# A change to a kernel

A Trainium2 kernel in raw Bass. Each change is traced through the code before it is run; then its result is given, and at the end why.

## The inputs

The reference program's inputs, by name, type and shape:

~~~text
x: float32 [32, 64, 128]
ctx_1024: float32 [32, 64, 128]
L0_xattn_Wq: float32 [128, 128]
L0_xattn_bq: float32 [128]
L0_xattn_Wk: float32 [128, 128]
L0_xattn_bk: float32 [128]
L0_xattn_Wv: float32 [128, 128]
L0_xattn_bv: float32 [128]
L0_xattn_Wo: float32 [128, 128]
L0_xattn_bo: float32 [128]
L0_ffn_w_gate: float32 [128, 8]
L0_ffn_w_g: float32 [8, 128, 176]
L0_ffn_w_u: float32 [8, 128, 176]
L0_ffn_w_d: float32 [8, 176, 128]
L1_xattn_Wq: float32 [128, 128]
L1_xattn_bq: float32 [128]
L1_xattn_Wk: float32 [128, 128]
L1_xattn_bk: float32 [128]
L1_xattn_Wv: float32 [128, 128]
L1_xattn_bv: float32 [128]
L1_xattn_Wo: float32 [128, 128]
L1_xattn_bo: float32 [128]
L1_ffn_gate_w: float32 [128, 8]
L1_ffn_W1: float32 [8, 128, 512]
L1_ffn_b1: float32 [8, 512]
L1_ffn_W2: float32 [8, 512, 128]
L1_ffn_b2: float32 [8, 128]
~~~

## The kernel

This version passes the check below. Parts that the changes do not touch are left out, as marked.

~~~python
from contextlib import ExitStack
import numpy as np
import concourse.bass as bass
from concourse import mybir
F32 = mybir.dt.float32
F16 = mybir.dt.float16
BF16 = mybir.dt.bfloat16
U32 = mybir.dt.uint32
ALU = mybir.AluOpType
ACT = mybir.ActivationFunctionType
AX = mybir.AxisListType
P = 128
SEQ = 64
PER_TILE = P // SEQ
D = 128
HEADS = 16
HD = D // HEADS
PAIRS = HEADS // 2
QUADS = 4
QUAD = HEADS // QUADS
HALF = HEADS * SEQ // 2
VW = HD + 1
EXPERTS = 8
# ... lines 24 to 26 left out
STEPS0 = HID0 // P
STEPS1 = M1 // P
G = 4
EPS = 1e-5
WSCALE = 1024.0
ASCALE = 16.0
HI_ROW, LO_ROW, HI2_ROW = 0, 32, 64
def positive_wait(eng, sem, value):
    if not isinstance(value, int) or value > 0:
        eng.wait_ge(sem, value)
def build(nc, a, out):
    tokens = a["x"].shape[0] * a["x"].shape[1]
    TILES = tokens // P
    GROUPS = TILES // G
    GT = G * P
    with ExitStack() as ctx:
        def sb(name, shape, dt):
            return ctx.enter_context(nc.sbuf_tensor(name, shape, dt))
        def sems(names, suffix=""):
            return {n: ctx.enter_context(nc.semaphore(n + suffix)) for n in names.split()}
# ... lines 47 to 58 stand in the diff
        iota8 = sb("iota8", [P, EXPERTS], F32)
        expert_rows = sb("expert_rows", [P, HID0], F16)
        two_rows = sb("two_rows", [P, P], F16)
        w_raw = sb("w_raw", [P, 8, P], F32)
        wT = sb("wT", [P, 2, 8, P], F16)
# ... lines 64 to 68 left out
        bias_sum = sb("bias_sum", [33, 2, P], F32)
# ... lines 70 to 73 left out
        wq32 = sb("wq32", [P, 2, P], F32)
        identb = sb("identb", [P, P], BF16)
# ... lines 76 to 84 left out
        vals_flat = sb("vals", [P, 2 * TILES * PER_TILE * PAIRS * 2 * VW], F16)
        vals = vals_flat[:, :].rearrange("p (i t b a h v) -> p i t b a h v", i=2, t=TILES, b=PER_TILE, a=PAIRS, h=2)
        wg = sb("wg", [P, 2, HID0], F16)
        wu = sb("wu", [P, 2, HID0], F16)
# ... lines 89 to 110 left out
        p_f = carve([2, 4 * P], F32)
        mx = carve([2, HEADS], F32)
        m_cols = carve([2, P], BF16)
# ... lines 114 to 118 left out
        xT32 = carve([2, GT], F32)
# ... lines 120 to 123 left out
        act_f = carve([4, GT], F32)
        gated = carve([4, GT], F32)
        hid = carve([4, 2, GT], F16)
        combT = carve([tokens], F16)
# ... lines 128 to 133 stand in the diff
        top_f = carve([TILES, 2], F32)
        diff = carve([TILES], F32)
        prob = carve([TILES, 2], F32)
        one_hot = carve([2, TILES, EXPERTS], F32)
        comb = carve([TILES, EXPERTS], F32)
        comb16 = carve([TILES, P], F16)
# ... lines 140 to 153 stand in the diff
        w_out = [wg, wu, wd]
        chunks = [a["L1_ffn_W1"][e:e + 2].rearrange("e d f -> d e f") for e in range(0, EXPERTS, 2)]
        chunks += [a["L1_ffn_W2"][e:e + 2].rearrange("e (j p) d -> p (e j) d", p=P) for e in range(0, EXPERTS, 2)]
        CHUNK_STEPS = (2, 7, 12, 17)
        PIECE_STEPS = (1, 3, 5, 7, 9, 11)
        PIECES = len(PIECE_STEPS)
# ... lines 160 to 163 left out
        def alive(t):
            return not isinstance(t, int) or 0 <= t < TILES
        def value_parts(j, h2):
            rows = slice(64 * h2, 64 * h2 + 64)
            f = ps[rows, 4 + j % 2, :].rearrange("p (s a h v) -> p s a h v", s=4, h=2, v=HD)[:, :, :, h2, :]
            hi, lo = (vals[rows, c, 2 * j:2 * j + 2, :, :, h2, 0:HD].rearrange("p t b a v -> p (t b) a v") for c in range(2))
# ... lines 170 to 172 left out
        def _(sp):
# ... lines 174 to 227 left out
        def _(act):
            act.wait_ge(s["ones"], 1)
            for n, name in enumerate(["L0_xattn_bq", "L0_xattn_bk", "L0_xattn_bv", "L1_xattn_bq", "L1_xattn_bk", "L1_xattn_bv"]):
                act.dma_start(col_raw[N_B1 + n:N_B1 + n + 1, :], a[name].rearrange("(o p) -> o p", o=1)).then_inc(s["ld_k"], 16)
# ... lines 232 to 239 stand in the diff
                act.wait_ge(KV["k_ps"], n + 1)
                nc.scalar.activation(k_T[:, 0, g * GT:(g + 1) * GT], ps[:, 2 + g % 2, :], ACT.Identity,
                                     bias=bias16[:, 3 * l + 1:3 * l + 2]).then_inc(KV["k_hi"], 1)
            def values_high(l, j):
                act.wait_ge(KV["v_ps"], 2 * GROUPS * l + j + 1)
                for h2 in range(2):
                    hi, lo, f = value_parts(j, h2)
# ... lines 247 to 261 left out
            def attention(l):
                q = A
                def step(t):
# ... lines 265 to 282 left out
                    if alive(t + 2):
                        for h in range(2):
                            act.wait_ge(q["fold"], 2 * T + 5 + h)
                            positive_wait(act, q["p_ps"], 2 * T + 1 + h)
                            nc.scalar.activation(probs[:, t % 2, h * HALF:(h + 1) * HALF], ps[:, 2 * (t % 2) + h, :], ACT.Exp,
                                                 scale=float(HD) ** -0.5 / ASCALE ** 2).then_inc(q["ex"], 1)
                    if alive(t + 1):
                        positive_wait(act, q["p_lop"], T)
# ... lines 291 to 306 stand in the diff
                if l == 0:
                    act.wait_ge(q["ct_ps"], 2)
                    nc.scalar.activation(combT[:, tokens // 2:tokens], half_bank[7], ACT.Copy).then_inc(q["ct_a"], 1)
            def experts0():
                q = F[0]
                with act.Fori(0, GROUPS // 2) as i:
                    for k in range(2 * STEPS0 + 1):
                        n = 2 * STEPS0 * i + k
                        if k < 2 * STEPS0:
# ... lines 316 to 318 left out
                            nc.scalar.activation(act_f[:, k % 4, :], ps[:, k % 2, :], ACT.Silu,
                                                 scale=1 / WSCALE).then_inc(q["act"], 1)
# ... lines 321 to 331 left out
            def experts1():
                q = F[1]
                K = GROUPS * STEPS1
# ... lines 335 to 355 left out
            def context_high(g):
                act.wait_ge(s["ct_ps"], g + 1)
                nc.scalar.activation(ctx_T[:, 0, g * GT:(g + 1) * GT], ps[:, g % 2, :], ACT.Copy).then_inc(s["ct_hi"], 1)
            context_high(0)
            context_high(1)
            for g in range(GROUPS):
                keys_high(0, g)
                values_high(0, 2 * g)
                values_high(0, 2 * g + 1)
# ... lines 365 to 373 stand in the diff
            for g in range(GROUPS):
                keys_high(1, g)
                values_high(1, 2 * g)
                values_high(1, 2 * g + 1)
                if g == 0:
                    act.wait_ge(F[0]["res"], GROUPS + 1)
# ... lines 380 to 387 left out
        def _(pool):
# ... lines 389 to 393 left out
            def rstds(t, width, n, slot=0):
                pool.wait_ge(s["agg"], n + width)
                nc.gpsimd.tensor_tensor(mv[:, bass.ds(t, width), :], mv_now[:, slot:slot + width, :],
                                        zero_eps[:, :].unsqueeze(1).broadcast_to([P, width, 2]), ALU.add).then_inc(s["ag"], width)
                pool.wait_ge(s["ag"], n + width)
                nc.gpsimd.tensor_tensor(rstd[:, bass.ds(t, width)], mv[:, bass.ds(t, width), 1:2].rearrange("p a o -> p (a o)"),
                                        minus_half[:, 0:1].broadcast_to([P, width]), ALU.pow).then_inc(s["rs"], width)
            def queries_normalise(l, g):
                positive_wait(pool, KV["xt_ps"], GROUPS * l + g - 1)
                pool.wait_ge(s["rs"], 2 * l * TILES + G * (g + 1))
                for t in range(G * g, G * g + G):
                    nc.gpsimd.tensor_scalar(fx[:, g % 2, (t % G) * P:(t % G + 1) * P], x[:, t, :], mv[:, t, 0:1], rstd[:, t:t + 1],
                                            ALU.subtract, ALU.mult).then_inc(KV["xh"], 1)
            def attention(l):
# ... lines 408 to 427 stand in the diff
            q = F[0]
            with pool.Fori(0, GROUPS // 2) as i:
                for k in range(2 * STEPS0):
                    n = 2 * STEPS0 * i + k
                    pool.wait_ge(q["hi"], n + 1)
                    nc.gpsimd.tensor_tensor(hid[:, k % 4, 1, :], gated[:, k % 4, :], hid[:, k % 4, 0, :],
                                            ALU.subtract).then_inc(q["lo"], 1)
# ... lines 435 to 442 left out
        def _(dve):
            def carry_wait():
                nc.vector.tensor_copy(wait_carrier[:, 1:2], wait_carrier[:, 0:1])
            def spread(t, slot):
                nc.vector.bn_stats(stats[:, slot, :], x[:, t, :]).then_inc(s["st"], 1)
            def mean_var(slot):
                nc.vector.bn_aggr(mv_now[:, slot, :], stats[:, slot, :]).then_inc(s["agg"], 1)
            nc.vector.memset(col_raw[:, :], 0.0).then_inc(s["ones"], 1)
            nc.vector.memset(zero_eps[:, 0:1], 0.0)
            nc.vector.memset(wait_carrier[:, :], 0.0).then_inc(s["ones"], 1)
            nc.vector.memset(zero_eps[:, 1:2], EPS).then_inc(s["ones"], 1)
            nc.vector.memset(bias_rows[:, :, :], 0.0).then_inc(s["ones"], 1)
            nc.vector.memset(b2_rows[:, :], 0.0).then_inc(s["ones"], 1)
            dve.wait_ge(s["ones"], 5)
            nc.vector.memset(m_cols[:, 0, :], 0.0)
            nc.vector.memset(m_cols[:, 1, :], 0.0)
# ... lines 459 to 465 stand in the diff
                for l in range(2):
                    nc.vector.tensor_copy(bv_cols[:, l, 0, 0:64:32], bias16[:, 3 * l + 2:3 * l + 3].broadcast_to([P, 2])).then_inc(s["bv"], 1)
                dve.wait_ge(s["bv"], 2)
                for l in range(2):
                    nc.vector.tensor_tensor(bv_cols[:, l, 1, 0:64:32], bias16[:, 3 * l + 2:3 * l + 3].broadcast_to([P, 2]), bv_cols[:, l, 0, 0:64:32],
                                            ALU.subtract).then_inc(s["bv"], 1)
            def output_bias():
                dve.wait_ge(s["bo_ps"], 1)
                for r in (0, 32):
                    nc.vector.scalar_tensor_tensor(bias_sum[r:r + 1, :, :], bias_raw[r:r + 1, :, :], ASCALE ** 2,
                                                   ps[r:r + 1, 6, 0:2 * P].rearrange("p (l d) -> p l d", l=2), ALU.mult, ALU.add).then_inc(s["bo"], 1)
                dve.wait_ge(s["bo"], 2)
                nc.vector.tensor_copy(bias_rows[0:1, :, :], bias_sum[0:1, :, :]).then_inc(s["bo"], 1)
                nc.vector.tensor_copy(bias_hi[32:33, :, :], bias_sum[32:33, :, :]).then_inc(s["bo"], 1)
                dve.wait_ge(s["bo"], 4)
# ... lines 481 to 500 stand in the diff
                r = slice(HI2_ROW, HI2_ROW + EXPERTS)
                nc.vector.tensor_scalar(b2_hi[r, :], b2_raw[r, :], WSCALE, None, ALU.mult).then_inc(s["small_hi"], 1)
                for l in range(2):
                    nc.vector.tensor_scalar(gate_w[:, l, 0, :], gate_raw[:, l, :], WSCALE, None, ALU.mult).then_inc(s["small_hi"], 1)
                dve.wait_ge(s["small_hi"], 5)
                nc.vector.scalar_tensor_tensor(b2_rows[r, :], b2_raw[r, :], WSCALE, b2_hi[r, :], ALU.mult, ALU.subtract).then_inc(s["small_lo"], 1)
                for l in range(2):
                    nc.vector.scalar_tensor_tensor(gate_w[:, l, 1, :], gate_raw[:, l, :], WSCALE, gate_w[:, l, 0, :],
                                                   ALU.mult, ALU.subtract).then_inc(s["small_lo"], 1)
# ... lines 510 to 514 left out
            def values_low(l, j):
                for h2 in range(2):
                    dve.wait_ge(KV["v_hi"], 4 * GROUPS * l + 2 * j + h2 + 1)
                    hi, lo, f = value_parts(j, h2)
# ... lines 519 to 524 left out
            def attention(l):
# ... lines 526 to 528 left out
                def statistics(t):
                    dve.wait_ge(q["res"], TILES * l + t + 1)
                    positive_wait(dve, s["agg"], t + ((2 * l + 1) * TILES - 1))
                    spread(t, t % 2)
                    dve.wait_ge(s["st"], t + (2 * l + 1) * TILES + 1)
                    positive_wait(dve, s["ag"], t + ((2 * l + 1) * TILES - 1))
                    mean_var(t % 2)
# ... lines 536 to 541 stand in the diff
                        nc.vector.reciprocal(rden[:, u, :].rearrange("p (a h) -> p a h", h=2), o[:, :, 0, :, HD]).then_inc(q["rd"], 1)
                        dve.wait_ge(q["rd"], T)
                        positive_wait(dve, q["ot_ps"], T - 2)
                        for b in range(PER_TILE):
                            rows = slice(64 * b, 64 * b + 64)
                            nc.vector.tensor_tensor(
# ... lines 548 to 553 stand in the diff
                        nc.vector.tensor_tensor(pT[:, (t + 1) % 2, 1, 0:4, :].rearrange("p a b -> p (a b)"), ps[:, 4, :],
# ... lines 555 to 593 stand in the diff
            def chunk0_low(n):
                c, r = n // 2, slice(n % 2 * HID0 // 2, (n % 2 + 1) * HID0 // 2)
                dve.wait_ge(s["ch_hi"], n + 1)
                nc.vector.scalar_tensor_tensor(w_out[c][:, 1, r], w_stage0[c][:, r], WSCALE, w_out[c][:, 0, r],
# ... lines 598 to 607 stand in the diff
                nc.vector.tensor_copy(top_f, top_i[:, :, 0:2]).then_inc(q["idx"], 1)
                dve.wait_ge(q["idx"], TILES + 1)
                dve.wait_ge(s["cst"], 32)
                for c in range(2):
                    nc.vector.tensor_tensor(one_hot[:, c, :, :], iota8[:, :].unsqueeze(1).broadcast_to([P, TILES, EXPERTS]),
                                            top_f[:, :, c:c + 1].broadcast_to([P, TILES, EXPERTS]), ALU.is_equal).then_inc(q["oh"], 1)
                dve.wait_ge(q["ex"], 1)
                nc.vector.tensor_scalar(diff, prob[:, :, 1], 1.0, None, ALU.add).then_inc(q["pr"], 1)
# ... lines 616 to 618 left out
                nc.vector.tensor_tensor(prob[:, :, 1], prob[:, :, 1], prob[:, :, 0], ALU.mult).then_inc(q["pr"], 1)
# ... lines 620 to 625 left out
                nc.vector.tensor_tensor(comb, one_hot[:, 0, :, :], one_hot[:, 1, :, :], ALU.add).then_inc(q["cb"], 1)
                dve.wait_ge(q["cb"], 1)
                for col in (HI_ROW, HI2_ROW):
                    nc.vector.tensor_copy(comb16[:, :, col:col + EXPERTS], comb).then_inc(q["c16"], 1)
                dve.wait_ge(q["c16"], 2)
                nc.vector.tensor_tensor(comb16[:, :, LO_ROW:LO_ROW + EXPERTS], comb, comb16[:, :, HI_ROW:HI_ROW + EXPERTS],
                                        ALU.subtract).then_inc(q["c16"], 1)
                for h in range(1 + l):
# ... lines 634 to 662 stand in the diff
                with dve.Fori(0, GROUPS // 2) as i:
                    for k in range(2 * STEPS0):
                        n = 2 * STEPS0 * i + k
                        dve.wait_ge(q["act"], n + 1)
                        nc.vector.scalar_tensor_tensor(act_f[:, k % 4, :], ps[:, 2 + k % 2, :], 1 / WSCALE, act_f[:, k % 4, :],
                                                       ALU.mult, ALU.mult).then_inc(q["t1"], 1)
                        dve.wait_ge(q["t1"], n + 1)
                        if k >= 4:
                            dve.wait_ge(q["lo"], n - 3)
                        nc.vector.tensor_tensor(gated[:, k % 4, :], ps[:, 4 + k % 2, :], act_f[:, k % 4, :], ALU.mult).then_inc(q["gt"], 1)
# ... lines 673 to 700 left out
            def experts1():
# ... lines 702 to 708 left out
                nc.vector.tensor_scalar(comb, comb, 1 / WSCALE, None, ALU.mult).then_inc(q["cb"], 1)
                dve.wait_ge(q["cb"], 2)
                K = GROUPS * STEPS1
# ... lines 712 to 716 left out
                        nc.vector.tensor_tensor(hid[:, k % 4, 1, :], act_f[:, k % 4, :], hid[:, k % 4, 0, :], ALU.subtract).then_inc(q["lo"], 1)
# ... lines 718 to 730 left out
            def accumulate(e, g, done):
                q = F[1]
                dve.wait_ge(q["down"], STEPS1 * done)
                for t in range(G):
                    ins = nc.vector.scalar_tensor_tensor(x[:, G * g + t, :], ps[:, 4 + g % 2, t * P:(t + 1) * P],
                                                         comb[:, G * g + t, bass.ds(e, 1)], x[:, G * g + t, :], ALU.mult, ALU.add)
                ins.then_inc(q["res"], 1)
            def context_low(g):
                dve.wait_ge(s["ct_hi"], g + 1)
# ... lines 740 to 763 stand in the diff
            for g in range(GROUPS):
                keys_low(1, g)
# ... lines 766 to 774 left out
        def _(pe):
            def three(dst, lhs, rhs, start=True, stop=True, **kw):
                pe.matmul(dst, lhs[0], rhs[0], start=start, stop=False, **kw)
                pe.matmul(dst, lhs[0], rhs[1], start=False, stop=False, **kw)
                return pe.matmul(dst, lhs[1], rhs[0], start=False, stop=stop, **kw)
            pe.wait_ge(s["ids"], 16)
# ... lines 781 to 787 stand in the diff
                return wT[:, 0, n, :], wT[:, 1, n, :]
            def transpose_context(g):
                pe.wait_ge((s["ld_c0"], s["ld_c1"], s["ld_c2"], s["ld_c3"])[g], 16)
                positive_wait(pe, s["ct_lo"], g - 1)
                for n in range(G):
                    mm = pe.transpose(ps[:, g % 2, n * P:(n + 1) * P], ctx_raw[:, G * g + n, :], ident[:, :])
                mm.then_inc(s["ct_ps"], 1)
# ... lines 795 to 800 left out
            def project_values(l, j):
# ... lines 802 to 805 left out
                for n in range(4):
                    c = [ctx_T[:, i, (4 * j + n) * SEQ:(4 * j + n + 1) * SEQ] for i in range(2)]
                    for ci, wi in ((0, 0), (0, 1), (1, 0)):
                        for h2 in range(2):
                            mm = pe.matmul(ps[64 * h2:64 * h2 + 64, 4 + j % 2, n * P:(n + 1) * P], c[ci], wv[wi],
                                           start=(ci + wi == 0), stop=(ci == 1))
                mm.then_inc(KV["v_ps"], 1)
            def turn_queries(l, g):
# ... lines 814 to 816 left out
                for k in range(G):
                    mm = pe.transpose(ps[:, 6, k * P:(k + 1) * P], fx[:, g % 2, k * P:(k + 1) * P], ident[:, :])
# ... lines 819 to 824 left out
            def output_bias():
                pe.wait_ge(s["wt_lo"], 2)
                pe.wait_ge(s["bv"], 4)
                for l in range(2):
                    mm = three(ps[0:64, 6, l * P:(l + 1) * P], (bv_cols[:, l, 0, :], bv_cols[:, l, 1, :]), W(l, "o"))
                mm.then_inc(s["bo_ps"], 1)
            def attention(l):
# ... lines 832 to 835 left out
                def step(t):
                    T = TILES * l + t
                    if alive(t + 1):
                        for h in range(2):
                            pe.wait_ge(q["ex"], 2 * T + 3 + h)
                            positive_wait(pe, (q["p_lo"], q["p_f"])[h], T + 1)
                            for n in range(4):
# ... lines 843 to 848 stand in the diff
                        positive_wait(pe, q["res"], min(T - 1, TILES * (l + 1)))
                        pe.transpose(m_bank, m_cols[:, t % 2, :], identb[:, :]).then_inc(q["mt_ps"], 1)
                    if alive(t + 3):
                        v = (t + 3) % 2
                        if t + 3 < G:
                            pe.wait_ge(KV["kd0"], 16 * QUADS * QUAD * (l + 1))
# ... lines 855 to 858 left out
                    if alive(t - 1):
                        pe.wait_ge(q["on"], 2 * T)
                        pe.wait_ge(q["mt"], min(T + 3, TILES * (l + 1)))
                        positive_wait(pe, q["res"], T - 1)
                        pe.transpose(ps[:, 7, 0:P], o_n[:, (t - 1) % 2, :], ident[:, :]).then_inc(q["ot_ps"], 1)
                    if alive(t + 2):
                        v = t % 2
                        pe.wait_ge(q["mt"], T + 3)
                        for h in range(2):
# ... lines 868 to 873 stand in the diff
                    if alive(t - 1):
                        pe.wait_ge(q["ot_lo"], T)
                        dst = ps[:, 7, P:2 * P]
                        three(dst, (oT[:, (t - 1) % 2, 0, :], oT[:, (t - 1) % 2, 1, :]), W(l, "o"), stop=False)
                        pe.matmul(dst, two_rows[:, :], bias_rows[:, l, :], start=False, stop=True).then_inc(q["y_ps"], 1)
                    if alive(t):
                        pe.wait_ge(q["p_hi"], 2 * T + 2)
                        pe.wait_ge(q["p_lo"], T + 1)
                        pe.wait_ge(q["p_lop"], T + 1)
                        positive_wait(pe, q["on"], 2 * T)
                        if l == 0 and t == 0:
                            pe.wait_ge(s["bo"], 5)
                        for n in range(PAIRS):
                            w = PER_TILE * 2 * VW
# ... lines 888 to 897 stand in the diff
                        rows = slice(32 * n, 32 * n + 32)
                        qi, ki = ((0, 0), (0, 1), (1, 0))[i]
                        for b in range(PER_TILE):
                            tok = slice(P * t + SEQ * b, P * t + SEQ * b + SEQ)
                            mm = pe.matmul(ps[64 * b:64 * b + 64, 2 * v + n // 2, HALF // 2 * odd:HALF // 2 * (odd + 1)].rearrange("p (j k) -> p j k", j=QUAD),
                                           q_T[rows, qi, tok], keys[rows, ki, :, tok], start=(odd == 0 and i == 0), stop=False, skip_group_check=True)
# ... lines 904 to 939 stand in the diff
                    c = (t % 8) * P
                    mm = pe.transpose(half_bank[6 + t // 8][:, c:c + P], comb16[:, t, :], ident16[:, :])
                    if t % 8 == 7:
                        mm.then_inc(q["ct_ps"], 1)
            def down(dst, h, w, first, last):
                for t in range(G):
# ... lines 946 to 974 stand in the diff
                            down(ps[:, 6 + half, :], hid[:, j % 4, :, :],
                                 (wd[:, 0, f * P:(f + 1) * P], wd[:, 1, f * P:(f + 1) * P]), f == 0, f == STEPS0 - 1).then_inc(q["down"], 1)
            K1 = GROUPS * STEPS1
            LAG1 = 3
            def up(e, k, n):
                q = F[1]
                g, f = divmod(k, STEPS1)
# ... lines 982 to 990 left out
            def experts1():
                q = F[1]
                def output_biases(g):
                    if g >= 2:
                        pe.wait_ge(q["b2_r"], g - 1)
                    for t in range(G):
                        r = slice((G * g + t) * P, (G * g + t + 1) * P)
                        mm = pe.matmul(ps[:, 6 + g % 2, t * P:(t + 1) * P], combT[:, r], b2_rows[:, :], start=True, stop=True)
# ... lines 999 to 1023 left out
            for g in range(GROUPS):
                project_keys(0, g)
                project_values(0, 2 * g)
                project_values(0, 2 * g + 1)
# ... lines 1028 to 1039 stand in the diff
            for g in range(GROUPS):
                project_keys(1, g)
                project_values(1, 2 * g)
                project_values(1, 2 * g + 1)
                if g == 0:
                    pe.wait_ge(F[0]["res"], GROUPS + 1)
# ... lines 1046 to 1075 left out
~~~

## The check

Each version is built for the chip and then run in the instruction-level simulator with its race detector on. The run must end, and the outputs must be finite and agree with the reference within bounds. A version can fail by a data race, a semaphore race, a deadlock, NaN or inf, wrong values, a read of memory that it has not written, or a refusal by the build. The simulator fills memory that was never written with NaN and refuses most reads of bytes that still belong to an earlier tile.

## Change 1, to the kernel above

~~~diff
--- before.py
+++ after.py
@@ -47,12 +47,12 @@
         x = sb("x_res", [P, TILES, D], F32)
         mv = sb("mean_var", [P, TILES, 2], F32)
         rstd = sb("rstd", [P, TILES], F32)
-        mv_now = sb("mv_now", [P, G, 2], F32)
+        mv_now = sb("mv_now", [P, 2 * G, 2], F32)
         act_warm = sb("act_warm", [P, 2], F32)
         zero_eps = sb("zero_eps", [P, 2], F32)
         b1_now = sb("b1_now", [P, STEPS1], F32)
         minus_half = sb("minus_half", [P, 1], F32)
-        stats = sb("stats", [P, G, 6], F32)
+        stats = sb("stats", [P, 2 * G, 6], F32)
         wait_carrier = sb("wait_carrier", [P, 2], F32)
         ident = sb("ident", [P, P], F32)
         ident16 = sb("ident16", [P, P], F16)
@@ -128,6 +128,7 @@
         fx = carve([2, G * P], F32)
         xTa = carve([2, tokens], F16)
         k_T = xTa
+        rows_now = [fx[:, 0, :], fx[:, 1, :], xT32[:, 0, :], xT32[:, 1, :]]
         logits = carve([TILES, EXPERTS], F32)
         top_v = carve([TILES, 8], F32)
         top_i = carve([TILES, 8], F32).bitcast(U32)
@@ -140,14 +141,14 @@
         ps = ctx.enter_context(nc.psum_tensor("ps", [P, 8, 512], F32))
         half_bank = [ps[:, b, :].bitcast(F16) for b in range(8)]
         m_bank = ps[:, 7, 2 * P:2 * P + P // 2].bitcast(BF16)
-        xta_bank = (0, 1, 0, 1)
-        logit_bank = (3, 4)
-        NORMALISE, TRANSPOSE, HIGH, LOW, LOGITS, RANK = (11, 12, 15), (13, 14, 16), (13, 14, 16), (13, 14, 16), (14, 15, 16), (15, 16)
+        PARTS = ((0, 4), (4, 8), (8, 12), (12, 15), (15, 16))
+        part_bank = (0, 1, 2, 3, 5)
+        POOL_ROWS = 12
         s = sems("ld_x0 ld_x1 ld_x2 ld_x3 ld_c0 ld_c1 ld_c2 ld_c3 ld_w0 ld_w1 ld_k ld_s col_ps cols ids ones wt_ps wt_hi wt_lo ct_ps ct_hi ct_lo "
                  "small_hi small_lo zero st agg ag rs out_d ch0_in ch_in0 ch_in1 ch_hi ch_lo cst bv bo_ps bo")
         KV = sems("k_ps k_hi k_lo v_ps v_hi v_lo kd0 kd1 xh xt_ps xt q_ps q_hi q_lo", "_kv")
         A = sems("s_half s_ps mx mh ml mt_ps mt fold ex p_ps p_hi p_f p_lo p_lop o_ps rd on ot_ps ot_hi ot_lo y_ps res", "_a")
-        F = [sems("xh xt_ps xt_hi xt_lo lg_ps lg top idx ex pr oh cb c16 ct_ps ct_a ct_d "
+        F = [sems("xh xd xt_ps xt_hi xt_lo lg_ps lg top idx ex pr oh cb c16 ct_ps ct_a ct_d "
                   "up act hi lo down res " + ("t1 gt", "b1 b2_ps b2_r")[l], f"_f{l}") for l in range(2)]
         w_in = [a["L0_ffn_w_g"].rearrange("e d m -> d e m"), a["L0_ffn_w_u"].rearrange("e d m -> d e m"),
                 a["L0_ffn_w_d"].rearrange("e m d -> (e m) d").rearrange("(j p) d -> p j d", p=P)]
@@ -232,8 +233,8 @@
             act.dma_start(col_raw[0:N_B1, :], a["L1_ffn_b1"].rearrange("e (j p) -> (e j) p", p=P)).then_inc(s["ld_k"], 16)
             def weights_high(l):
                 act.wait_ge(s["wt_ps"], l + 1)
-                nc.scalar.activation(wq32[:, l, :], ps[:, 6 + l, 0:P], ACT.Copy, scale=ASCALE).then_inc(s["wt_hi"], 1)
-                nc.scalar.activation(wT[:, 0, 4 * l + 1:4 * l + 4, :], ps[:, 6 + l, P:4 * P].rearrange("p (a b) -> p a b", a=3),
+                nc.scalar.activation(wq32[:, l, :], ps[:, 6, 0:P], ACT.Copy, scale=ASCALE).then_inc(s["wt_hi"], 1)
+                nc.scalar.activation(wT[:, 0, 4 * l + 1:4 * l + 4, :], ps[:, 6, P:4 * P].rearrange("p (a b) -> p a b", a=3),
                                      ACT.Copy, scale=ASCALE).then_inc(s["wt_hi"], 1)
             def keys_high(l, g):
                 n = GROUPS * l + g
@@ -291,16 +292,21 @@
                         nc.scalar.activation(p_f[:, (t + 1) % 2, :], ps[:, 5, :], ACT.Copy).then_inc(q["p_f"], 1)
                     if l == 0 and t in PIECE_STEPS:
                         split_high(PIECE_STEPS.index(t))
-                    if t in HIGH:
-                        routing_high(F[l], HIGH.index(t))
+                    if t == TILES - 3:
+                        routing_high(F[l], 0)
+                        routing_high(F[l], 1)
+                    if t == TILES - 2:
+                        routing_high(F[l], 2)
                 for t in range(-3, TILES + 1):
                     step(t)
-            def routing_high(q, g):
-                act.wait_ge(q["xt_ps"], g + 1)
-                nc.scalar.activation(xTa[:, 0, g * GT:(g + 1) * GT], ps[:, xta_bank[g], :], ACT.Copy).then_inc(q["xt_hi"], 1)
+            def routing_high(q, p):
+                t0, t1 = PARTS[p]
+                act.wait_ge(q["xt_ps"], p + 1)
+                nc.scalar.activation(xTa[:, 0, t0 * P:t1 * P], ps[:, part_bank[p], 0:(t1 - t0) * P], ACT.Copy).then_inc(q["xt_hi"], 1)
             def routing(l):
                 q = F[l]
-                routing_high(q, GROUPS - 1)
+                routing_high(q, 3)
+                routing_high(q, 4)
                 act.wait_ge(q["pr"], 1)
                 nc.scalar.activation(prob[:, :, 1], diff, ACT.Exp).then_inc(q["ex"], 1)
                 nc.scalar.activation(act_warm[:, l:l + 1], minus_half[:, :], (ACT.Silu, ACT.Gelu)[l])
@@ -365,9 +371,8 @@
                 turned_queries(0, g)
                 if g + 2 < GROUPS:
                     context_high(g + 2)
-                if g == 1:
-                    weights_high(1)
                 queries_high(0, g)
+            weights_high(1)
             attention(0)
             routing(0)
             experts0()
@@ -408,20 +413,35 @@
                 q = A
                 def step(t):
                     T = TILES * l + t
+                    if alive(t - 2):
+                        j = t - 2
+                        rstds(j, 1, j + (2 * l + 1) * TILES, j % 2)
+                        if j < POOL_ROWS:
+                            pool.wait_ge(s["rs"], j + (2 * l + 1) * TILES + 1)
+                            nc.gpsimd.tensor_scalar(rows_now[j // G][:, j % G * P:(j % G + 1) * P], x[:, j, :], mv[:, j, 0:1], rstd[:, j:j + 1],
+                                                    ALU.subtract, ALU.mult).then_inc(F[l]["xh"], 1)
+                    if alive(t + 3):
+                        v = (t + 3) % 2
+                        pool.wait_ge(q["mx"], 2 * T + 8)
+                        positive_wait(pool, q["mt_ps"], T + 2)
+                        m4 = mx[:, v, :].rearrange("p (n j) -> p n j", n=QUADS)
+                        m_hi, m_lo = (m_cols[:, v, :].rearrange("p (n c j) -> p n c j", n=QUADS, j=QUAD)[:, :, c, :] for c in range(2))
+                        nc.gpsimd.tensor_copy(m_hi, m4).then_inc(q["mh"], 1)
+                        pool.wait_ge(q["mh"], T + 4)
+                        nc.gpsimd.tensor_tensor(m_lo, m4, m_hi, ALU.subtract).then_inc(q["ml"], 1)
                     if alive(t + 1):
                         pool.wait_ge(q["p_f"], T + 2)
                         pool.wait_ge(q["p_hi"], 2 * T + 4)
                         positive_wait(pool, q["o_ps"], T)
                         nc.gpsimd.tensor_tensor(pT[:, (t + 1) % 2, 1, 4:8, :].rearrange("p a b -> p (a b)"), p_f[:, (t + 1) % 2, :],
                                                 pT[:, (t + 1) % 2, 0, 4:8, :].rearrange("p a b -> p (a b)"), ALU.subtract).then_inc(q["p_lop"], 1)
-                    if alive(t - 2):
-                        rstds(t - 2, 1, t + ((2 * l + 1) * TILES - 2), t % 2)
+                pool.wait_ge(KV["q_ps"], GROUPS * (l + 1))
                 for t in range(-3, TILES + 2):
                     step(t)
             pool.wait_ge(s["zero"], 4)
             pool.wait_ge(s["ones"], 2)
             for g in range(GROUPS):
-                rstds(G * g, G, G * g)
+                rstds(G * g, G, G * g, g % 2 * G)
                 queries_normalise(0, g)
             attention(0)
             pool.wait_ge(s["rs"], 2 * TILES)
@@ -459,7 +479,7 @@
             nc.vector.memset(keys[:, 0, :, :].rearrange("p j k -> p (j k)").bitcast(F32), 0.0).then_inc(s["ones"], 1)
             def weights_low(l):
                 dve.wait_ge(s["wt_hi"], 2 * l + 2)
-                nc.vector.scalar_tensor_tensor(wT[:, 1, 4 * l + 1:4 * l + 4, :].rearrange("p a b -> p (a b)"), ps[:, 6 + l, P:4 * P], ASCALE,
+                nc.vector.scalar_tensor_tensor(wT[:, 1, 4 * l + 1:4 * l + 4, :].rearrange("p a b -> p (a b)"), ps[:, 6, P:4 * P], ASCALE,
                                                wT[:, 0, 4 * l + 1:4 * l + 4, :].rearrange("p a b -> p (a b)"),
                                                ALU.mult, ALU.subtract).then_inc(s["wt_lo"], 1)
             def value_bias_columns():
@@ -481,20 +501,21 @@
                 nc.vector.tensor_tensor(bias_rows[32:33, :, :], bias_sum[32:33, :, :], bias_hi[32:33, :, :], ALU.subtract).then_inc(s["bo"], 1)
             def group_statistics(g):
                 dve.wait_ge((s["ld_x0"], s["ld_x1"], s["ld_x2"], s["ld_x3"])[g], 16)
-                positive_wait(dve, s["agg"], G * g)
+                positive_wait(dve, s["agg"], G * (g - 1))
                 for t in range(G):
-                    spread(G * g + t, t)
+                    spread(G * g + t, g % 2 * G + t)
                 dve.wait_ge(s["st"], G * g + G)
-                positive_wait(dve, s["ag"], G * g)
+                positive_wait(dve, s["ag"], G * (g - 1))
                 for t in range(G):
-                    mean_var(t)
+                    mean_var(g % 2 * G + t)
             weights_low(0)
-            dve.wait_ge(s["zero"], 2)
-            for h2 in range(2):
-                r = slice(64 * h2, 64 * h2 + 64)
-                nc.vector.memset(vals[r, 0, :, :, :, h2, HD:VW].rearrange("p t b a o -> p (t b a) o"), 1.0).then_inc(s["ones"], 1)
-            nc.vector.tensor_copy(ident16[:, :], ident[:, :])
-            nc.vector.tensor_copy(identb[:, :], ident[:, :]).then_inc(s["ones"], 1)
+            def constant_parts():
+                dve.wait_ge(s["zero"], 2)
+                for h2 in range(2):
+                    r = slice(64 * h2, 64 * h2 + 64)
+                    nc.vector.memset(vals[r, 0, :, :, :, h2, HD:VW].rearrange("p t b a o -> p (t b a) o"), 1.0).then_inc(s["ones"], 1)
+                nc.vector.tensor_copy(ident16[:, :], ident[:, :])
+                nc.vector.tensor_copy(identb[:, :], ident[:, :]).then_inc(s["ones"], 1)
             def small_operands():
                 for r in (HI_ROW, LO_ROW):
                     nc.vector.tensor_scalar(b2_rows[r:r + EXPERTS, :], b2_raw[r:r + EXPERTS, :], WSCALE, None, ALU.mult).then_inc(s["small_hi"], 1)
@@ -536,6 +557,10 @@
                 def step(t):
                     T = TILES * l + t
                     u = (t - 1) % 2
+                    if l == 0 and t == -1:
+                        output_bias()
+                    if l == 0 and t == 1:
+                        small_operands()
                     if alive(t - 1):
                         dve.wait_ge(q["o_ps"], T)
                         o = ps[:, 6, 0:PAIRS * PER_TILE * 2 * VW].rearrange("p (a b h v) -> p a b h v", b=2, h=2, v=VW)
@@ -548,6 +573,10 @@
                                 o_n[rows, u, :].rearrange("p (a h v) -> p a h v", h=2, v=HD), o[rows, :, b, :, 0:HD],
                                 rden[rows, u, :].rearrange("p (a h o) -> p a h o", h=2, o=1).broadcast_to([64, PAIRS, 2, HD]),
                                 ALU.mult).then_inc(q["on"], 1)
+                    if t == TILES - 1:
+                        low(F[l], 2)
+                    if t == TILES:
+                        rank(F[l], 1)
                     if alive(t + 1):
                         dve.wait_ge(q["p_hi"], 2 * T + 3)
                         positive_wait(dve, q["o_ps"], T)
@@ -555,39 +584,37 @@
                                                 pT[:, (t + 1) % 2, 0, 0:4, :].rearrange("p a b -> p (a b)"), ALU.subtract).then_inc(q["p_lo"], 1)
                     if alive(t - 2):
                         statistics(t - 2)
+                    if t == TILES - 2:
+                        low(F[l], 0)
+                    if t == TILES:
+                        normalise(l, TILES - 4)
+                        normalise(l, TILES - 3)
                     if alive(t - 1):
                         dve.wait_ge(q["ot_hi"], T)
                         positive_wait(dve, q["y_ps"], T - 2)
                         nc.vector.tensor_tensor(oT[:, u, 1, :], ps[:, 7, 0:P], oT[:, u, 0, :], ALU.subtract).then_inc(q["ot_lo"], 1)
+                    if t == TILES - 2:
+                        low(F[l], 1)
+                    if t == TILES - 1:
+                        rank(F[l], 0)
+                    if t == TILES:
+                        rank(F[l], 2)
                     if alive(t + 3):
                         v = (t + 3) % 2
                         dve.wait_ge(q["s_ps"], T + 4)
+                        positive_wait(dve, q["ml"], T + 2)
                         for h in range(2):
                             nc.vector.tensor_reduce(mx[:, v, h * hh:(h + 1) * hh], ps[:, 2 * v + h, :].rearrange("p (h k) -> p h k", k=SEQ),
                                                     axis=AX.X, op=ALU.max).then_inc(q["mx"], 1)
-                        dve.wait_ge(q["mx"], 2 * T + 8)
-                        positive_wait(dve, q["mt_ps"], T + 2)
-                        m4 = mx[:, v, :].rearrange("p (n j) -> p n j", n=QUADS)
-                        m_hi, m_lo = (m_cols[:, v, :].rearrange("p (n c j) -> p n c j", n=QUADS, j=QUAD)[:, :, c, :] for c in range(2))
-                        nc.vector.tensor_copy(m_hi, m4).then_inc(q["mh"], 1)
                     if alive(t - 1):
                         dve.wait_ge(q["y_ps"], T)
                         nc.vector.scalar_tensor_tensor(x[:, t - 1, :], ps[:, 7, P:2 * P], inv, x[:, t - 1, :], ALU.mult, ALU.add).then_inc(q["res"], 1)
-                    if alive(t + 3):
-                        dve.wait_ge(q["mh"], T + 4)
-                        nc.vector.tensor_tensor(m_lo, m4, m_hi, ALU.subtract).then_inc(q["ml"], 1)
                     if l == 0 and t in PIECE_STEPS:
                         chunk0_low(PIECE_STEPS.index(t))
                     if l == 0 and t == -2:
                         output_bias()
                     if l == 0 and t == 0:
                         small_operands()
-                    if t in RANK:
-                        rank(F[l], RANK.index(t))
-                    if t in LOW:
-                        low(F[l], LOW.index(t))
-                    if t in NORMALISE:
-                        normalise(l, NORMALISE.index(t))
                 for t in range(-3, TILES + 1):
                     step(t)
                 statistics(TILES - 1)
@@ -598,10 +625,12 @@
                                                ALU.mult, ALU.subtract).then_inc(s["ch_lo"], 1)
             def routing(l):
                 q = F[l]
-                normalise(l, GROUPS - 1)
-                rank(q, GROUPS - 2)
-                low(q, GROUPS - 1)
-                rank(q, GROUPS - 1)
+                normalise(l, TILES - 2)
+                normalise(l, TILES - 1)
+                low(q, 3)
+                low(q, 4)
+                rank(q, 3)
+                rank(q, 4)
                 dve.wait_ge(q["top"], TILES)
                 nc.vector.tensor_tensor(diff, top_v[:, :, 1], top_v[:, :, 0], ALU.subtract).then_inc(q["pr"], 1)
                 dve.wait_ge(q["idx"], TILES)
@@ -634,29 +663,26 @@
                     dve.wait_ge(q["ct_ps"], h + 1)
                     r = slice(h * tokens // 2, (h + 1) * tokens // 2)
                     nc.vector.tensor_copy(combT[:, r], half_bank[6 + h]).then_inc(q["ct_d"], 1)
-            def normalise(l, g):
-                q = F[l]
-                if g >= 2:
-                    dve.wait_ge(q["xt_ps"], g - 1)
-                for t in range(G * g, G * g + G):
-                    dve.wait_ge(s["rs"], t + (1 + (2 * l + 1) * TILES))
-                    nc.vector.tensor_scalar(fx[:, g % 2, (t % G) * P:(t % G + 1) * P], x[:, t, :], mv[:, t, 0:1], rstd[:, t:t + 1],
-                                            ALU.subtract, ALU.mult).then_inc(q["xh"], 1)
-            def rank(q, g):
-                dve.wait_ge(q["lg_ps"], g + 1)
-                r = slice(G * g, G * g + G)
-                nc.vector.tensor_scalar(logits[:, r, :], ps[:, logit_bank[g % 2], G * g * EXPERTS:G * (g + 1) * EXPERTS].rearrange("p (t e) -> p t e", e=EXPERTS),
+            def normalise(l, t):
+                dve.wait_ge(s["rs"], t + (1 + (2 * l + 1) * TILES))
+                nc.vector.tensor_scalar(rows_now[t // G][:, t % G * P:(t % G + 1) * P], x[:, t, :], mv[:, t, 0:1], rstd[:, t:t + 1],
+                                        ALU.subtract, ALU.mult).then_inc(F[l]["xd"], 1)
+            def rank(q, p):
+                t0, t1 = PARTS[p]
+                dve.wait_ge(q["lg_ps"], p + 1)
+                nc.vector.tensor_scalar(logits[:, t0:t1, :], ps[:, part_bank[p], 0:(t1 - t0) * EXPERTS].rearrange("p (t e) -> p t e", e=EXPERTS),
                                         1 / WSCALE, None, ALU.mult).then_inc(q["lg"], 1)
-                dve.wait_ge(q["lg"], g + 1)
-                for t in range(G * g, G * g + G):
+                dve.wait_ge(q["lg"], p + 1)
+                for t in range(t0, t1):
                     nc.vector.max(top_v[:, t, :], logits[:, t, :]).then_inc(q["top"], 1)
-                for t in range(G * g, G * g + G):
+                for t in range(t0, t1):
                     dve.wait_ge(q["top"], t + 1)
                     nc.vector.max_index(top_i[:, t, :], top_v[:, t, :], logits[:, t, :]).then_inc(q["idx"], 1)
-            def low(q, g):
-                dve.wait_ge(q["xt_hi"], g + 1)
-                r = slice(g * GT, (g + 1) * GT)
-                nc.vector.tensor_tensor(xTa[:, 1, r], ps[:, xta_bank[g], :], xTa[:, 0, r], ALU.subtract).then_inc(q["xt_lo"], 1)
+            def low(q, p):
+                t0, t1 = PARTS[p]
+                dve.wait_ge(q["xt_hi"], p + 1)
+                nc.vector.tensor_tensor(xTa[:, 1, t0 * P:t1 * P], ps[:, part_bank[p], 0:(t1 - t0) * P], xTa[:, 0, t0 * P:t1 * P],
+                                        ALU.subtract).then_inc(q["xt_lo"], 1)
             def experts0():
                 q = F[0]
                 nc.vector.memset(wait_carrier[:, :], 0.0).then_inc(q["res"], 1)
@@ -740,24 +766,25 @@
                 r = slice(g * GT, (g + 1) * GT)
                 nc.vector.tensor_tensor(ctx_T[:, 1, r], ps[:, g % 2, :], ctx_T[:, 0, r], ALU.subtract).then_inc(s["ct_lo"], 1)
             context_low(0)
+            context_low(1)
             group_statistics(0)
-            context_low(1)
+            group_statistics(1)
             dve.wait_ge(s["cols"], 1)
             for g in range(GROUPS):
                 keys_low(0, g)
                 values_low(0, 2 * g)
                 values_low(0, 2 * g + 1)
-                if g + 1 < GROUPS:
-                    group_statistics(g + 1)
-                if g + 2 < GROUPS:
-                    context_low(g + 2)
                 if g == 0:
                     value_bias_columns()
-                if g == 1:
-                    weights_low(1)
+                    constant_parts()
+                if g + 2 < GROUPS:
+                    group_statistics(g + 2)
+                    context_low(g + 2)
+                if g == 2:
                     dve.wait_ge(s["ld_s"], 16 * (1 + 4 + 2 + 3 + 1))
                     nc.vector.tensor_copy(minus_ones[:, :], ones_raw).then_inc(s["ones"], 1)
                 queries_low(0, g)
+            weights_low(1)
             attention(0)
             routing(0)
             experts0()
@@ -781,7 +808,7 @@
             def transpose_weights(l):
                 pe.wait_ge((s["ld_w0"], s["ld_w1"])[l], 16 * 4)
                 for n in range(4):
-                    mm = pe.transpose(ps[:, 6 + l, n * P:(n + 1) * P], w_raw[:, 4 * l + n, :], ident[:, :])
+                    mm = pe.transpose(ps[:, 6, n * P:(n + 1) * P], w_raw[:, 4 * l + n, :], ident[:, :])
                 mm.then_inc(s["wt_ps"], 1)
             def W(l, which):
                 n = 4 * l + "qkvo".index(which)
@@ -843,6 +870,8 @@
                                 c = (4 * h + n) * P
                                 mm = pe.transpose(ps[:, 4 + h, n * P:(n + 1) * P], probs[:, (t + 1) % 2, c:c + P], ident[:, :])
                             mm.then_inc(q["p_ps"], 1)
+                    if l == 0 and t == -2:
+                        output_bias()
                     if alive(t + 2):
                         pe.wait_ge(q["ml"], T + 3)
                         positive_wait(pe, q["mt"], T + 2)
@@ -868,6 +897,16 @@
                             r = slice(64 * h, 64 * h + 64)
                             pe.matmul(ps[:, 2 * v + h, :], m_T[r, v, :], minus_ones[r, :], start=False, stop=True,
                                       skip_group_check=True).then_inc(q["fold"], 1)
+                    if t == TILES - 3:
+                        turn_part(l, 0)
+                        turn_part(l, 1)
+                    if t == TILES - 2:
+                        turn_part(l, 2)
+                    if t == TILES - 1:
+                        part_logits(l, 0)
+                        part_logits(l, 1)
+                    if t == TILES:
+                        part_logits(l, 2)
                     if alive(t + 3):
                         pe.wait_ge(q["s_half"], T + 4)
                         scores(t + 3, (t + 3) % 2, 1).then_inc(q["s_ps"], 1)
@@ -888,10 +927,6 @@
                             mm = three(ps[:, 6, n * w:(n + 1) * w].rearrange("p (b v) -> p b v", b=PER_TILE), (pT[:, t % 2, 0, n, :], pT[:, t % 2, 1, n, :]),
                                        [vals[:, i, t, :, n, :, :].rearrange("p b h v -> p b (h v)") for i in range(2)])
                         mm.then_inc(q["o_ps"], 1)
-                    if t in TRANSPOSE:
-                        transpose_group(l, TRANSPOSE.index(t))
-                    if t in LOGITS:
-                        group_logits(l, LOGITS.index(t))
                 def scores(t, v, odd):
                     for first, i in ((0, 0), (0, 1), (2, 0), (0, 2), (2, 1), (2, 2)):
                         n = first + odd
@@ -904,36 +939,45 @@
                     return mm
                 for t in range(-3, TILES + 1):
                     step(t)
-            def transpose_group(l, g):
+            def turn_part(l, p):
                 q = F[l]
-                if g < 2:
+                t0, t1 = PARTS[p]
+                if p < 2:
                     pe.wait_ge(A["ex"], 2 * TILES * l + 2 * (TILES - 1))
+                elif p < 4:
+                    pe.wait_ge(A["ex"], 2 * TILES * (l + 1))
                 else:
-                    pe.wait_ge(q["xt_lo"], g - 1)
-                for k in range(G):
-                    pe.wait_ge(q["xh"], G * g + k + 1)
-                    mm = pe.transpose(ps[:, xta_bank[g], k * P:(k + 1) * P], fx[:, g % 2, k * P:(k + 1) * P], ident[:, :])
+                    pe.wait_ge(A["p_f"], TILES * (l + 1))
+                for t in range(t0, t1):
+                    if t < POOL_ROWS:
+                        pe.wait_ge(q["xh"], t + 1)
+                    else:
+                        pe.wait_ge(q["xd"], t - POOL_ROWS + 1)
+                    mm = pe.transpose(ps[:, part_bank[p], (t - t0) * P:(t - t0 + 1) * P], rows_now[t // G][:, t % G * P:(t % G + 1) * P], ident[:, :])
                 mm.then_inc(q["xt_ps"], 1)
-            def group_logits(l, g):
+            def part_logits(l, p):
                 q = F[l]
+                t0, t1 = PARTS[p]
                 pe.wait_ge(s["small_lo"], 3)
-                pe.wait_ge(q["xt_lo"], g + 1)
-                if g == 0:
-                    pe.wait_ge(A["ex"], 2 * TILES * (l + 1))
-                if g == 1:
-                    pe.wait_ge(A["p_lo"], TILES * (l + 1))
-                if g >= 2:
-                    pe.wait_ge(q["lg"], g - 1)
-                for t in range(G * g, G * g + G):
+                pe.wait_ge(q["xt_lo"], p + 1)
+                for t in range(t0, t1):
                     r = slice(t * P, (t + 1) * P)
-                    mm = three(ps[:, logit_bank[g % 2], t * EXPERTS:(t + 1) * EXPERTS], (xTa[:, 0, r], xTa[:, 1, r]),
+                    mm = three(ps[:, part_bank[p], (t - t0) * EXPERTS:(t - t0 + 1) * EXPERTS], (xTa[:, 0, r], xTa[:, 1, r]),
                                (gate_w[:, l, 0, :], gate_w[:, l, 1, :]))
                 mm.then_inc(q["lg_ps"], 1)
             def routing(l):
                 q = F[l]
-                transpose_group(l, GROUPS - 1)
-                group_logits(l, GROUPS - 1)
-                if l == 1:
+                turn_part(l, 3)
+                turn_part(l, 4)
+                part_logits(l, 3)
+                part_logits(l, 4)
+                if l == 0:
+                    pe.wait_ge(q["lg"], 4)
+                    pe.wait_ge(s["ch_lo"], PIECES)
+                    gate_up(0)
+                    gate_up(1)
+                else:
+                    pe.wait_ge(q["lg"], 3)
                     expert1_start()
                 pe.wait_ge(q["c16"], 3)
                 for t in range(TILES):
@@ -946,29 +990,38 @@
                     r = slice(t * P, (t + 1) * P)
                     mm = three(dst[:, r], (h[:, 0, r], h[:, 1, r]), w, start=first and t == 0, stop=last, skip_group_check=True)
                 return mm
+            K0 = 2 * STEPS0
+            LAG0 = 3
+            def place0(n):
+                i, k = divmod(n, K0)
+                f = slice((k % STEPS0) * P, (k % STEPS0 + 1) * P)
+                tok = slice(1024 * i + GT * (k // STEPS0), 1024 * i + GT * (k // STEPS0) + GT)
+                return i, k, f, tok
+            def gate_up(n):
+                i, k, f, tok = place0(n)
+                xs = (xTa[:, 0, tok], xTa[:, 1, tok])
+                positive_wait(pe, F[0]["gt"], n - 1)
+                three(ps[:, k % 2, :], (wg[:, 0, f], wg[:, 1, f]), xs)
+                three(ps[:, 2 + k % 2, :], (wu[:, 0, f], wu[:, 1, f]), xs)
             def experts0():
                 q = F[0]
-                pe.wait_ge(s["ch_lo"], PIECES)
-                K = 2 * STEPS0
-                LAG = 3
-                with pe.Fori(0, GROUPS // 2) as i:
-                    for k in range(K + LAG):
-                        if k < K:
-                            n = K * i + k
-                            f = slice((k % STEPS0) * P, (k % STEPS0 + 1) * P)
-                            tok = bass.ds(1024 * i + GT * (k // STEPS0), GT)
-                            xs = (xTa[:, 0, tok], xTa[:, 1, tok])
+                pe.wait_ge(q["ct_d"], 1)
+                for i in range(GROUPS // 2):
+                    for k in range(K0 + LAG0):
+                        n = K0 * i + k
+                        if k < K0:
+                            _, _, f, tok = place0(n)
                             if k >= 2:
-                                pe.wait_ge(q["gt"], n - 1)
-                            three(ps[:, k % 2, :], (wg[:, 0, f], wg[:, 1, f]), xs)
-                            three(ps[:, 2 + k % 2, :], (wu[:, 0, f], wu[:, 1, f]), xs)
-                            if k == 0:
+                                gate_up(n)
+                            if n == K0:
                                 pe.wait_ge(q["ct_a"], 1)
-                                pe.wait_ge(q["ct_d"], 1)
+                            positive_wait(pe, q["gt"], n - 1)
                             pe.matmul(ps[:, 4 + k % 2, :], expert_rows[:, f], combT[:, tok], start=True, stop=True).then_inc(q["up"], 1)
-                        if k >= LAG:
-                            j = k - LAG
-                            pe.wait_ge(q["lo"], K * i + (j + 1))
+                        elif i == 0 and k < K0 + 2:
+                            gate_up(n)
+                        if k >= LAG0:
+                            j = k - LAG0
+                            pe.wait_ge(q["lo"], K0 * i + (j + 1))
                             if j == 0:
                                 pe.wait_ge(q["res"], 2 * i + 1)
                             half, f = divmod(j, STEPS0)
@@ -1028,12 +1081,8 @@
                 turn_queries(0, g)
                 if g + 2 < GROUPS:
                     transpose_context(g + 2)
-                if g == 1:
-                    pe.wait_ge(KV["q_lo"], g)
-                    transpose_weights(1)
-                    pe.wait_ge(s["wt_lo"], 2)
                 project_queries(0, g)
-            output_bias()
+            transpose_weights(1)
             attention(0)
             routing(0)
             experts0()
~~~

### Trace

1. Hunks in order.
 - `mv_now` and `stats` grow from 4 to 8 slots.
 - `rows_now` names four fp32 row buffers, made of `fx` and `xT32`.
 - `PARTS`, `part_bank` and `POOL_ROWS` replace the group constants; semaphore `xd` is added.
 - ACT: `weights_high` reads bank 6 for both layers, `routing_high` works per part, `weights_high(1)` moves to just before attention.
 - Pool: computes rows 0 to 11 and takes over `m_hi`/`m_lo`.
 - DVE: `weights_low` uses bank 6, statistics use double slots, `constant_parts` becomes a function. In `attention`, calls to `output_bias` (t == -1) and `small_operands` (t == 1) are added, and routing calls are moved. `normalise`, `rank` and `low` work per row or part.
 - PE: bank 6 for weight transposes, `output_bias` moved inside step -2, `turn_part`/`part_logits` added, `experts0` unrolled with `gate_up`.

2. Statistics slots. Groups 0 and 1 use slots 0..3 and 4..7. Group 2 reuses 0..3 after `agg >= 4` and `ag >= 4`, which covers group 0. Group 3 waits for 8. Pool reads slot `g % 2 * G`, the slot DVE wrote. In attention, slots 0 and 1 keep the `agg`/`ag` waits of `statistics`. Consistent.

3. Bank 6 for the layer 1 weights. PE transposes after `project_queries(0, 3)`, whose waits are left out. The readers are `weights_high(1)` and then `weights_low(1)`, which waits `wt_hi >= 4`. PE `output_bias` overwrites bank 6 at step -2 after `wt_lo >= 2`, which follows both reads. All three engines reach these calls before attention, so there is no cycle.

4. `constant_parts`. It still brings `ones` from 6 to 9 before `minus_ones` makes it 10, so the order of counts holds. The code before the printed waits that might need `identb` or the ones column earlier is left out; the printed reads are in attention.

5. Pool m columns. For t = -3, l = 0: T = -3, `mx >= 2` after the two reduces, then `mh >= 1`, then `ml` = 1. DVE overwrites `mx` slot v only after `ml >= T + 2`: for tile 2 (t = -1) this is `ml >= 1`, and tile 0 used that slot. PE waits `ml >= T + 3`: at t = -2 this is 1. The operands are all SBUF (`mx`, `m_cols`), legal for GpSimd. Closed by the `ml` wait.

6. Can Pool rows collide with queries? Pool waits `q_ps >= 4` for layer 0 before attention, so `fx` and `xT32` have been consumed by the query projection. Row 7 is made at Pool step 9, and PE `turn_part(l, 1)` at step 13 waits `xh >= 8`. Row 11 is made at step 13; `turn_part(l, 2)` at step 14 waits `xh >= 12`. Rows 12 and 13 come from DVE at step 16, 14 and 15 in `routing`, with `xd >= 1..4`.

7. Banks of the parts. Parts 0 and 1 use banks 0 and 1, last holding tile 14; `ex >= 30` covers its exponentials. Part 2 uses bank 2 after `ex >= 32`. Part 4 uses bank 5 after `p_f >= 16`, with ACT's reading done; DVE's `p_lo` reads bank 4, not 5. Logits overwrite the same bank after `xt_lo >= p + 1`, and `xt_lo` follows the ACT read through `xt_hi`. No conflict is found here.

8. Is there a cycle at the tail? DVE step 15 issues `ot_lo` before `rank(0)`. PE step 15 issues `part_logits(0)` and `(1)` needing `xt_lo >= 2`, given in DVE step 14 (`low(0)`, `low(1)`). `rank(0)` therefore gets `lg_ps`. At step 16 `rank(2)` follows `ot_lo`, and PE needs `xt_lo >= 3` from DVE step 15. No cycle.

9. DVE `output_bias` calls. The added line is `if l == 0 and t == -1: output_bias()`. The older lines `if l == 0 and t == -2: output_bias()` and `if l == 0 and t == 0: small_operands()` are unchanged context lines of the hunk. How often does each function run in layer 0? At t = -2, late in the step, `output_bias` runs; at t = -1, first in the step, it runs again. `small_operands` runs at the end of step 0 and again at the start of step 1. PE runs its own `output_bias` once.

10. First `output_bias` call. `bo_ps >= 1`; two `scalar_tensor_tensor` bring `bo` to 2; wait 2; two copies bring it to 4; wait 4; the last subtraction makes 5. Ordered.

11. Second call. `bo` is already at least 4, and reaches 10 in total. The two `scalar_tensor_tensor` write `bias_sum[0:1]` and `bias_sum[32:33]` again. `dve.wait_ge(s["bo"], 2)` is met by the increments of the first call, so `tensor_copy(bias_rows[0:1, ...], bias_sum[0:1, ...])` reads a result whose completion nothing has awaited. Next, `tensor_copy(bias_hi[32:33, ...])` writes `bias_hi`, `dve.wait_ge(s["bo"], 4)` is also met by old counts, and the immediately following subtraction reads `bias_hi[32:33]`. This is a read after write on one engine with no semaphore.

12. Does queue order close it? The Trainium skill's VectorE page says that the DRAIN does not make a same-engine read after write safe, and that a tail of the previous op's output is read stale. An intervening op helps in some cases, but between the `bias_hi` copy and the subtraction there is none. The kernel's own waits on `bo` exist for this very pair. The rewritten bytes equal the old ones, so the values would stay right even when stale; the ordering is still missing.

13. `small_operands` repeats the pattern. In the second call `small_hi` is already 5, so `dve.wait_ge(s["small_hi"], 5)` passes at once, while `b2_hi[r, :]` and `gate_w[:, l, 0, :]` have just been rewritten and are then read by the `scalar_tensor_tensor` lines. The last `gate_w` high write (l = 1) and its low-part read are a few ops apart with no awaited increment.

14. Does the duplicate block anything? All waits are `>=` with lower values, so no deadlock. PE `bo >= 5` and `small_lo >= 3` can be met by the first calls. PE's later write of bank 6 at step 0 also waits `p_lo >= 1`, issued on DVE after the second call, so the bank reuse itself is covered.

15. `experts0`. `gate_up(0)` and `(1)` run after `lg >= 4` and `ch_lo`; banks 0 to 3 hold parts 0 to 3, all copied by then. For i = 0, k = K0 and K0 + 1, `gate_up(n)` starts the next half's pair, waiting `gt >= n - 1`; for i = 1 the k < 2 trips skip it. Each n runs once. The `ct_d`/`ct_a` waits stand before the `combT` reads.

16. Weighing. The routing rework holds in the printed lines. The certain defect is the doubled DVE call: the second `output_bias` has waits that are stale on every schedule, leaving unordered write and read of `bias_sum` and `bias_hi`, met at step -1 of layer 0; the doubled `small_operands` follows at step 1. The values would probably agree, so the race detector is the expected reporter. The forecast is a data race.

Verdict before the run: it fails with a data race (chance of passing: 6 in 100).

### Result

The version failed with a data race.

~~~text
RaceCondition: Single-core race (core 0)
WRITE(bias_sum) without proper synchronization with prior op READ(bias_sum) which is DVE instruction #89, but this WRITE is only synchronized with DVE instructions through #88.
Prior Instruction I-2237 : DVE TensorTensor wait:S[bo]>=4 out=[dt.float16@bias_rows_set+8192:[[256, 1], [1, 256]]] in=[dt.float32@bias_sum_set+8192:[[256, 1], [1, 256]], dt.float16@bias_hi_set+8192:[[256, 1], [1, 256]]] op=AluOpType.subtract  update:S[bo]++1
Current Instruction I-2240 : DVE TensorScalarPtr out=[dt.float32@bias_sum_set+8192:[[256, 1], [1, 256]]] in=[dt.float32@bias_raw_set+8192:[[256, 1], [1, 256]], 256, dt.float32@ps_set+134144:[[4096, 1], [1, 256]]] op0=AluOpType.mult reverse0=False op1=AluOpType.add reverse1=False apply_transpose=False is_tensor_scalar_addr=False is_scalar_tensor_tensor=True is_tensor_tensor_scan=False negate_second_output=False  update:S[bo]++1
~~~

## Trying a fix

Steps 9 to 11 found it, and step 13 the `small_operands` twin. I-2240 opens the second `output_bias` and rewrites `bias_sum`, read by I-2237, DVE #89, with order only through #88. Each function must run once; the older calls go, keeping the added ones.

~~~diff
--- before.py
+++ after.py
@@ -612,8 +612,4 @@
                     if l == 0 and t in PIECE_STEPS:
                         chunk0_low(PIECE_STEPS.index(t))
-                    if l == 0 and t == -2:
-                        output_bias()
-                    if l == 0 and t == 0:
-                        small_operands()
                 for t in range(-3, TILES + 1):
                     step(t)
~~~

With one call each, `bo` ends at 5 and `small_hi` at 5, so every wait on these two inside the two functions counts its own writes again. The calls at the head of steps -1 and 1 directly follow the ends of steps -2 and 0, so no DVE instruction changes place and no cycle arises. The risk is a second fault hidden behind the first, in the routing parts, the reuse of `xT32` or the unrolled `experts0`, where some lines are left out. Chance of passing: 80 in 100.

The patched version passed the check.

The patched version passed, which bears out that single calls remove the race; it was not run on a chip. One reading in the try is loose: "I-2240 opens the second `output_bias`" is false, since offset 8192 is row 32, the second of that call's two first writes. The patch cures the fault and gives up nothing: deleting the added calls instead would leave the same DVE order. No run tested the `small_operands` deletion alone.

## Why change 1 failed

The rule, from the message, is that between two DVE instructions, though on one engine, a rewrite needs a wait on the earlier read's completion or an explicit drain. Nothing on DVE waits for `bo` to reach 5, and the second call's only wait before its first writes, `bo_ps >= 1`, is already met. Before the change each function was called once, so no later write existed.

On a chip (not run) the reported pair looks harmless. The second call recomputes the same bytes from `bias_raw` and bank 6, and PE's next printed write of bank 6 waits `p_lo >= 1`, issued on DVE after that call. Either order leaves equal values, so only the checker objects.

The trace in hindsight. The forecast of a data race was right. Step 9 decided it by counting the calls and finding the old ones left as context, and steps 11 and 16 followed that to unordered accesses at step -1.

The reported pair differs from the pairs that step 11 named, which are reads after writes inside the second call. The checker met an earlier write after a read: the second call's row 32 write against the first call's last subtraction. Step 10 recorded that subtraction as bringing `bo` to 5 without asking who on DVE awaits 5.

The doubled `small_operands` of step 13 is the same slip at a second place. No run reported it, and the patched version lacks it. The passing run also agrees with the checks of the routing rework in steps 6 to 8 and of `experts0` in step 15. Steps 3 and 4 rest partly on left-out waits.

To carry over. When a change moves a call to another loop step, count how often it runs in total, including unchanged context lines. If it runs twice, check the second run's writes against the reads and writes of the first that nothing has awaited, and its reads against its own writes, because monotone semaphore waits that the first run has already met hold nothing back.
